# A change to a kernel

A Trainium2 kernel in Tile for eight cores. Each change is traced through the code before it is run; then its result is given, and at the end why.

## The inputs

From the reference program:

~~~python
kernel_name = 'mk_flamingo_gated_d1_seqx_r4_19befd'
~~~

The reference program's inputs, by name, type and shape, before any split over the cores:

~~~text
x: bfloat16 [8, 112, 256]
ctx_768: bfloat16 [8, 375, 192]
g_xattn: bfloat16 [1]
g_ffn: bfloat16 [1]
L0_xattn_Wq: bfloat16 [256, 256]
L0_xattn_bq: bfloat16 [256]
L0_xattn_Wk: bfloat16 [192, 256]
L0_xattn_bk: bfloat16 [256]
L0_xattn_Wv: bfloat16 [192, 256]
L0_xattn_bv: bfloat16 [256]
L0_xattn_Wo: bfloat16 [256, 256]
L0_xattn_bo: bfloat16 [256]
L0_ffn_wg: bfloat16 [256, 8]
L0_ffn_W: bfloat16 [8, 256, 256]
L0_ffn_b: bfloat16 [8, 256]
~~~

## The kernel

This version passes the check below. Lines that stand in the diff are not repeated here, as marked.

~~~python
from concourse import mybir, bass
F32 = mybir.dt.float32
BF = mybir.dt.bfloat16
I32 = mybir.dt.int32
A = mybir.AluOpType
ACT = mybir.ActivationFunctionType
X = mybir.AxisListType.X
CORES = ("core_a", "core_b", "hbm")
# ... lines 9 to 14 stand in the diff
        "ctx_768": (CORES, None, None),
        "L0_ffn_W": (CORES, None, None),
    }
def kernel(tc, ins, outs):
    nc = tc.nc
# ... lines 20 to 301 stand in the diff
~~~

## The check

Each version is built for the chip and then run in the instruction-level simulator with its race detector on. The run must end, and the outputs must be finite and agree with the reference within bounds. A version can fail by a data race, a semaphore race, a deadlock, NaN or inf, wrong values, a read of memory that it has not written, or a refusal by the build. The simulator fills memory that was never written with NaN and refuses most reads of bytes that still belong to an earlier tile. Tile gives a tile its slot at its first write; tiles of one tag take their slots in the order in which the code first writes them, while other ready work may be reordered; a deadlock over slots is found when the kernel is built.

## Change 1, to the kernel above

~~~diff
--- before.py
+++ after.py
@@ -9,6 +9,7 @@
 NT, NK, D, DC, H, HD, E = 112, 375, 256, 192, 16, 16, 8
 KP = 125
 SAFE_SCORE = 60.0
+WARM_MATMULS = 5
 def input_shard_spec():
     return {
         "x": (CORES, None, None),
@@ -20,282 +21,391 @@
     groups = [list(range(8))]
     out = outs[0]
     V, S, G, T = nc.vector, nc.scalar, nc.gpsimd, nc.tensor
-    with tc.sbuf_pool(name="sb", bufs=1) as sb:
+    ET = mybir.EngineType
+    with tc.sbuf_pool(name="sb", bufs=1) as sb, tc.psum_pool(name="ps", bufs=1) as ps, \
+            tc.manual_schedule():
         def t(shape, dt, name):
             return sb.tile(shape, dt, name=name)
+        def misc(shape, dt, name):
+            return ps.tile(shape, dt, name=name, tag="misc", bufs=2)
+        def bank(shape, dt, name):
+            return ps.tile(shape, dt, name=name, tag="aps", bufs=2)
         ctx_sb = t([KP, 3, DC], BF, "ctx_sb")
         x_sb = t([NT, D], BF, "x_sb")
         wk_sb = t([97, 2, D], BF, "wk_sb")
         wv_sb = t([97, 2, D], BF, "wv_sb")
         wq_sb = t([128, 2, D], BF, "wq_sb")
         bq_sb = t([1, D], BF, "bq_sb")
-        wo_pad = t([128, 4, D], BF, "wo_pad")
+        wo_sb = t([128, 2, D], BF, "wo_sb")
+        bo_sb = t([1, D], BF, "bo_sb")
         w_own = t([128, 2, D], BF, "w_own")
         wt_own = t([128, 2, D], BF, "wt_own")
         wt_all = t([128, E, 2, D], BF, "wt_all")
         wg_sb = t([128, 2, E], BF, "wg_sb")
-        b_sb = t([1, E * D], BF, "b_sb")
-        gx_bf = t([NT, 1], BF, "gx_bf")
-        gf_bf = t([NT, 1], BF, "gf_bf")
-        nc.sync.dma_start(out=ctx_sb[:], in_=ins["ctx_768"][0].rearrange("(p c) d -> p c d", c=3))
-        nc.scalar.dma_start(out=x_sb[:], in_=ins["x"][0])
-        wk = ins["L0_xattn_Wk"]
-        wv = ins["L0_xattn_Wv"]
-        nc.sync.dma_start(out=wk_sb[0:96, :, :], in_=wk.rearrange("(c p) n -> p c n", c=2))
+        b_sb = t([E, D], BF, "b_sb")
+        gx_bf = t([128, 1], BF, "gx_bf")
+        gf_bf = t([128, 1], BF, "gf_bf")
+        nc.sync.dma_start(out=x_sb[:], in_=ins["x"][0])
+        nc.scalar.dma_start(out=ctx_sb[:], in_=ins["ctx_768"][0].rearrange("(p c) d -> p c d", c=3))
+        nc.sync.dma_start(out=wk_sb[0:96, :, :], in_=ins["L0_xattn_Wk"].rearrange("(c p) n -> p c n", c=2))
         nc.scalar.dma_start(out=wq_sb[:], in_=ins["L0_xattn_Wq"].rearrange("(c p) n -> p c n", c=2))
         nc.sync.dma_start(out=wk_sb[96:97, 1, :], in_=ins["L0_xattn_bk"][:].unsqueeze(0))
-        nc.scalar.dma_start(out=bq_sb[:], in_=ins["L0_xattn_bq"][:].unsqueeze(0))
-        nc.sync.dma_start(out=wv_sb[0:96, :, :], in_=wv.rearrange("(c p) n -> p c n", c=2))
+        nc.sync.dma_start(out=bq_sb[:], in_=ins["L0_xattn_bq"][:].unsqueeze(0))
+        nc.sync.dma_start(out=wv_sb[0:96, :, :], in_=ins["L0_xattn_Wv"].rearrange("(c p) n -> p c n", c=2))
         nc.sync.dma_start(out=wv_sb[96:97, 1, :], in_=ins["L0_xattn_bv"][:].unsqueeze(0))
-        nc.scalar.dma_start(out=gx_bf[:], in_=ins["g_xattn"][:].unsqueeze(0).broadcast_to([NT, 1]))
-        nc.scalar.dma_start(out=gf_bf[:], in_=ins["g_ffn"][:].unsqueeze(0).broadcast_to([NT, 1]))
+        nc.sync.dma_start(out=gx_bf[:], in_=ins["g_xattn"][:].unsqueeze(0).broadcast_to([128, 1]))
+        nc.sync.dma_start(out=gf_bf[:], in_=ins["g_ffn"][:].unsqueeze(0).broadcast_to([128, 1]))
         nc.sync.dma_start(out=w_own[:], in_=ins["L0_ffn_W"][0].rearrange("(c p) h -> p c h", c=2))
+        nc.sync.dma_start(out=wo_sb[:], in_=ins["L0_xattn_Wo"].rearrange("(c p) n -> p c n", c=2))
+        nc.sync.dma_start(out=bo_sb[:], in_=ins["L0_xattn_bo"][:].unsqueeze(0))
+        nc.sync.dma_start(out=wg_sb[:], in_=ins["L0_ffn_wg"].rearrange("(c p) e -> p c e", c=2))
+        nc.sync.dma_start(out=b_sb[:], in_=ins["L0_ffn_b"][:])
         ident = t([128, 128], BF, "ident")
-        identf = t([128, 128], F32, "identf")
         ones = t([128, 128], BF, "ones")
+        quarter = t([128, 8], BF, "quarter")
         hm = t([128, 8], BF, "hm")
-        hmf = t([128, 8], F32, "hmf")
-        v_aug = t([KP, 3, H, 32], BF, "v_aug")
+        par = t([128, 2], F32, "par")
+        warm = t([128, 512], BF, "warm")
+        v_aug = t([KP, 3, H, 17], BF, "v_aug")
         ctxT = t([97, 2, NK], BF, "ctxT")
-        G.memset(ones[:], 1.0)
+        qblk = t([128, 2, 8, NT], BF, "qblk")
+        dume = t([1, 1], F32, "dume")
+        m2 = t([128, 2], BF, "m2")
+        V.memset(dume[:], 0.0)
+        V.memset(ones[:], 1.0)
+        V.memset(quarter[:], 0.25)
+        V.memset(warm[:], 0.0)
+        V.memset(qblk[:], 0.0)
+        V.memset(ctxT[96:97, 1, :], 1.0)
+        V.memset(v_aug[:, :, :, 16:17], 1.0)
+        V.memset(m2[:], 0.0)
+        mhalf = t([NT, 1], F32, "mhalf")
+        V.memset(mhalf[:], -0.5)
+        S.activation(out=dume[:], in_=dume[:], func=ACT.Exp)
         G.affine_select(out=ident[:], in_=ones[:], pattern=[[-1, 128]], compare_op=A.is_equal,
                         fill=0.0, base=0, channel_multiplier=1)
-        G.affine_select(out=hm[:], in_=ones[:, 0:8], pattern=[[-16, 8]], compare_op=A.is_ge,
+        G.affine_select(out=hm[:], in_=quarter[:], pattern=[[-16, 8]], compare_op=A.is_ge,
                         fill=0.0, base=0, channel_multiplier=1)
         G.affine_select(out=hm[:], in_=hm[:], pattern=[[16, 8]], compare_op=A.is_ge,
                         fill=0.0, base=15, channel_multiplier=-1)
-        G.tensor_scalar(out=hmf[:], in0=hm[:], scalar1=0.25, scalar2=None, op0=A.mult)
-        V.memset(ctxT[96:97, 1, :], 1.0)
-        G.memset(v_aug[:], 1.0)
-        G.memset(wo_pad[:], 0.0)
-        G.tensor_copy(out=identf[:], in_=ident[:])
-        wo_v = ins["L0_xattn_Wo"].rearrange("(g j d) n -> j d g n", g=4, j=4)
-        for j in range(4):
-            nc.sync.dma_start(out=wo_pad[32 * j:32 * j + 16, :, :], in_=wo_v[j])
-        nc.sync.dma_start(out=wo_pad[16:17, 0, :], in_=ins["L0_xattn_bo"][:].unsqueeze(0))
-        nc.sync.dma_start(out=wg_sb[:], in_=ins["L0_ffn_wg"].rearrange("(c p) e -> p c e", c=2))
-        nc.sync.dma_start(out=b_sb[:], in_=ins["L0_ffn_b"].rearrange("e d -> (e d)").unsqueeze(0))
-        iota8 = t([NT, E], F32, "iota8")
-        G.iota(iota8[:], [[1, E]], base=0, channel_multiplier=0, allow_small_or_imprecise_dtypes=True)
-        master = t([NT, 15, NT], BF, "master")
-        G.memset(master[:, 0:7, :], 1.0)
-        G.memset(master[:, 8:15, :], 0.0)
-        G.affine_select(out=master[:, 7, :], in_=ones[0:NT, 0:NT], pattern=[[1, NT]], compare_op=A.is_gt,
-                        fill=0.0, base=0, channel_multiplier=-1)
-        earlier = t([NT, 8, NT], BF, "earlier")
+        def pe_warm(n, width=512):
+            wps = ps.tile([128, 512], F32, name="wps", tag="aps", bufs=2)
+            for _ in range(n):
+                T.matmul(wps[:, 0:width], warm[:, 0:128], warm[:, 0:width], start=True, stop=True)
+        pe_warm(WARM_MATMULS)
+        kT = t([128, 2, NK], BF, "kT")
+        k2 = t([128, 2, NK], BF, "k2")
+        qT = t([128, 2, NT], BF, "qT")
+        q2 = t([128, 2, NT], BF, "q2")
+        expT = t([KP, 12, 448], BF, "expT")
+        attn = t([NT, D], BF, "attn")
+        attnT = t([128, 2, NT], BF, "attnT")
+        rec = t([NT, 4, 4], F32, "rec")
+        xn = t([NT, D], BF, "xn")
+        xc = t([NT, D], BF, "xc")
+        xnT = t([128, 2, NT], BF, "xnT")
+        mm = t([1, 2], F32, "mm")
+        safe = t([1, 1], I32, "safe")
+        def head_cols(w, g):
+            return w.rearrange("p (r g i) -> p g r i", r=4, g=2)[:, g, :, :]
+        st1 = t([NT, 6], F32, "st1")
+        mv1 = t([NT, 2], F32, "mv1")
+        rs1 = t([NT, 1], F32, "rs1")
+        V.bn_stats(out=st1[:], in_=x_sb[:])
+        V.bn_aggr(out=mv1[:], in_=st1[:])
+        V.tensor_scalar(out=rs1[:], in0=mv1[:, 1:2], scalar1=1e-5, scalar2=None, op0=A.add)
+        G.tensor_tensor(out=rs1[:], in0=rs1[:], in1=mhalf[:], op=A.pow)
+        V.tensor_reduce(out=par[:], in_=hm[:].rearrange("p (r a) -> p a r", a=2), axis=X, op=A.add)
         pid = G.partition_id()
-        G.tensor_copy(out=earlier[:], in_=master[:, bass.ds(7 - pid, 8), :])
-        eps = t([NT, 1], F32, "eps")
-        V.memset(eps[:], 1e-5)
-        lnw = t([NT, 1], F32, "lnw")
-        S.activation(out=lnw[:], in_=eps[:], func=ACT.Ln)
+        cps = []
+        for hc in range(2):
+            cp = misc([96, 3, 128], BF, "cps")
+            cps.append(cp)
+            for c in range(3):
+                T.transpose(cp[:, c, 0:KP], ctx_sb[:, c, 96 * hc:96 * hc + 96], ident[0:KP, 0:KP])
+        S.copy(out=ctxT[0:96, 0, :].rearrange("p (c k) -> p c k", c=3), in_=cps[0][:, :, 0:KP])
+        V.tensor_scalar(out=xn[:], in0=x_sb[:], scalar1=mv1[:, 0:1], scalar2=rs1[:], op0=A.subtract, op1=A.mult)
+        V.tensor_copy(out=ctxT[0:96, 1, :].rearrange("p (c k) -> p c k", c=3), in_=cps[1][:, :, 0:KP])
+        xps = bank([128, 2, 128], BF, "xps")
+        for c in range(2):
+            T.transpose(xps[:, c, 0:NT], xn[:, 128 * c:128 * c + 128], ident[0:NT, 0:NT])
+        V.tensor_copy(out=xnT[:], in_=xps[:, :, 0:NT])
+        kps = []
+        def kproj(g):
+            kp = misc([128, NK], F32, "kps")
+            kps.append(kp)
+            T.matmul(kp[:], head_cols(wk_sb[0:96, 0, :], g), ctxT[0:96, 0, :], start=True, stop=False)
+            T.matmul(kp[:], head_cols(wk_sb[0:97, 1, :], g), ctxT[0:97, 1, :], start=False, stop=True)
+        kproj(0)
+        S.copy(out=kT[:, 0, :], in_=kps[0][:])
+        qps = bank([128, 2, NT], F32, "qps")
+        for g in range(2):
+            T.matmul(qps[:, g, :], head_cols(wq_sb[:, 0, :], g), xnT[:, 0, :], start=True, stop=False)
+            T.matmul(qps[:, g, :], head_cols(wq_sb[:, 1, :], g), xnT[:, 1, :], start=False, stop=False)
+            T.matmul(qps[:, g, :], head_cols(bq_sb[:, :], g), ones[0:1, 0:NT], start=False, stop=True)
+        V.tensor_copy(out=qT[:], in_=qps[:])
+        def qmask(r):
+            p = slice(32 * r, 32 * r + 32)
+            for a in range(2):
+                V.tensor_scalar(out=qblk[p, :, 2 * r + a, :], in0=qT[p, :, :], scalar1=par[p, a:a + 1], scalar2=None,
+                                op0=A.mult)
+        qmask(0)
+        kproj(1)
+        V.tensor_copy(out=kT[:, 1, :], in_=kps[1][:])
+        for r in range(1, 4):
+            qmask(r)
+        def vproj(c):
+            vps = misc([KP, D], F32, "vps")
+            ks = slice(KP * c, KP * c + KP)
+            T.matmul(vps[:], ctxT[0:96, 0, ks], wv_sb[0:96, 0, :], start=True, stop=False)
+            T.matmul(vps[:], ctxT[0:97, 1, ks], wv_sb[0:97, 1, :], start=False, stop=True)
+            V.tensor_copy(out=v_aug[:, c, :, 0:16], in_=vps[:].rearrange("p (h d) -> p h d", h=H))
+        def scores(banks):
+            st = ps.tile([KP, 2, 512], F32, name="st", tag="st", bufs=2)
+            for n, b in enumerate(banks):
+                r = b // 3
+                for i in range(2):
+                    g, c = divmod(2 * (b % 3) + i, 3)
+                    T.matmul(st[:, n, 224 * i:224 * i + 224], kT[:, g, KP * c:KP * c + KP],
+                             qblk[:, g, 2 * r:2 * r + 2, :], start=True, stop=True)
+            return st
+        def exps(st, banks):
+            n = len(banks)
+            S.activation(out=expT[:, banks[0]:banks[0] + n, :], in_=st[:, 0:n, 0:448], func=ACT.Exp)
+        def pv_mm(ap, r, j, c):
+            g, a = divmod(j, 2)
+            s = 3 * g + c
+            o = 224 * (s % 2) + a * NT
+            T.matmul(ap[:, j, :], expT[:, 3 * r + s // 2, o:o + NT], v_aug[:, c, 4 * r + j, :],
+                     start=(c == 0), stop=(c == 2))
+        def pv(ap, r):
+            for j in range(4):
+                for c in range(3):
+                    pv_mm(ap, r, j, c)
+        def normalise(ap, r):
+            V.reciprocal(out=rec[:, r, :], in_=ap[:, :, 16])
+            V.tensor_tensor(out=attn[:, 64 * r:64 * r + 64].rearrange("p (j d) -> p j d", j=4), in0=ap[:, :, 0:16],
+                            in1=rec[:, r, :].unsqueeze(2).broadcast_to([NT, 4, 16]), op=A.mult)
+        def attn_transpose(k):
+            tp = misc([128, NT], BF, "tp")
+            T.transpose(tp[:], attn[:, 128 * k:128 * k + 128], ident[0:NT, 0:NT])
+            V.tensor_copy(out=attnT[:, k, :], in_=tp[:])
+        P = [[0], [1, 2], [3, 4], [5, 6], [7, 8], [9, 10], [11]]
+        st = {}
+        st[0] = scores(P[0])
+        exps(st[0], P[0])
+        st[1] = scores(P[1])
+        exps(st[1], P[1])
+        for c in range(3):
+            vproj(c)
+        G.tensor_tensor(out=k2[:], in0=kT[:], in1=kT[:], op=A.mult)
+        G.tensor_tensor(out=q2[:], in0=qT[:], in1=qT[:], op=A.mult)
+        st[2] = scores(P[2])
+        exps(st[2], P[2])
+        st[3] = scores(P[3])
+        exps(st[3], P[3])
+        a0 = bank([NT, 4, 17], F32, "a0")
+        pv(a0, 0)
+        normalise(a0, 0)
+        for hc in range(2):
+            wps = misc([128, 2, 128], BF, "wps")
+            for c in range(2):
+                T.transpose(wps[:, c, :], w_own[:, c, 128 * hc:128 * hc + 128], ident[:])
+            V.tensor_copy(out=wt_own[:, hc, :].rearrange("p (c f) -> p c f", c=2), in_=wps[:])
+        st[4] = scores(P[4])
+        exps(st[4], P[4])
+        nps = misc([128, 8, 8], F32, "nps")
+        for g in range(2):
+            for c in range(3):
+                T.matmul(nps[0:KP, 3 * g + c, :], k2[:, g, KP * c:KP * c + KP], hm[:], start=True, stop=True)
+            T.matmul(nps[0:NT, 6 + g, :], q2[:, g, :], hm[:], start=True, stop=True)
+        V.tensor_reduce(out=m2[0:KP, 0:1], in_=nps[0:KP, 0:6, :], axis=mybir.AxisListType.XY, op=A.max)
+        V.tensor_reduce(out=m2[0:NT, 1:2], in_=nps[0:NT, 6:8, :], axis=mybir.AxisListType.XY, op=A.max)
+        st[5] = scores(P[5])
+        exps(st[5], P[5])
+        a1 = bank([NT, 4, 17], F32, "a1")
+        pv(a1, 1)
+        normalise(a1, 1)
+        mps = misc([1, 2, 128], BF, "mps")
+        for i in range(2):
+            T.transpose(mps[:, i, :], m2[:, i:i + 1], ident[:])
+        V.tensor_reduce(out=mm[:], in_=mps[:], axis=X, op=A.max)
+        V.tensor_scalar(out=safe[:], in0=mm[:, 0:1], scalar1=mm[:, 1:2], scalar2=SAFE_SCORE ** 2,
+                        op0=A.mult, op1=A.is_lt)
+        attn_transpose(0)
+        with tc.collective(replica_groups=groups, shared_outs=[wt_all[:]], sems=1) as cc:
+            inc = cc.remote_dma_broadcast_einops(wt_all[:], wt_own[:], remote_sem=cc.sems[0],
+                                                 repeat="R p c f -> S p R c f")
+            cc.wait_inc(cc.sems[0], inc, acquire=[wt_all[:]])
         tg = []
         for nm, g in (("x", gx_bf), ("f", gf_bf)):
-            e = t([NT, 1], F32, "tg_e" + nm)
+            e = t([128, 1], F32, "tg_e" + nm)
             S.activation(out=e[:], in_=g[:], func=ACT.Exp, scale=2.0)
             V.tensor_scalar(out=e[:], in0=e[:], scalar1=1.0, scalar2=None, op0=A.add)
             V.reciprocal(out=e[:], in_=e[:])
             V.tensor_scalar(out=e[:], in0=e[:], scalar1=-2.0, scalar2=1.0, op0=A.mult, op1=A.add)
             tg.append(e)
         tgx, tgf = tg
-        def layernorm(src, dst, nm):
-            st = t([NT, 6], F32, "st" + nm)
-            mv = t([NT, 2], F32, "mv" + nm)
-            rs = t([NT, 1], F32, "rs" + nm)
-            V.bn_stats(out=st[:], in_=src)
-            V.bn_aggr(out=mv[:], in_=st[:])
-            S.activation(out=rs[:], in_=mv[:, 1:2], func=ACT.Ln, bias=eps[:])
-            S.activation(out=rs[:], in_=rs[:], func=ACT.Exp, scale=-0.5)
-            V.tensor_scalar(out=dst, in0=src, scalar1=mv[:, 0:1], scalar2=rs[:], op0=A.subtract, op1=A.mult)
-        kT = t([128, 2, NK], BF, "kT")
-        k2 = t([128, 2, NK], BF, "k2")
-        qT = t([128, 2, NT], BF, "qT")
-        q2 = t([128, 2, NT], BF, "q2")
-        qblk = t([128, 2, 8, NT], BF, "qblk")
-        expT = t([KP, 12, 4 * NT], BF, "expT")
-        attn = t([128, 4, NT], BF, "attn")
-        xn = t([NT, D], BF, "xn")
-        xnT = t([128, 2, NT], BF, "xnT")
+        wo_t = t([128, 2, D], BF, "wo_t")
+        wo_c = t([128, 2, D], BF, "wo_c")
+        bo_t = t([1, D], BF, "bo_t")
+        bo_c = t([1, D], BF, "bo_c")
+        wom = t([128, 2], F32, "wom")
+        bom = t([1, 1], F32, "bom")
+        V.tensor_scalar(out=wo_t[:], in0=wo_sb[:], scalar1=tgx[:], scalar2=None, op0=A.mult)
+        V.tensor_scalar(out=bo_t[:], in0=bo_sb[:], scalar1=tgx[0:1, :], scalar2=None, op0=A.mult)
+        V.tensor_reduce(out=wom[:], in_=wo_sb[:], axis=X, op=A.add)
+        V.tensor_reduce(out=bom[:], in_=bo_sb[:], axis=X, op=A.add)
+        V.tensor_scalar(out=wom[:], in0=wom[:], scalar1=1.0 / D, scalar2=None, op0=A.mult)
+        V.tensor_scalar(out=bom[:], in0=bom[:], scalar1=1.0 / D, scalar2=None, op0=A.mult)
+        for k in range(2):
+            V.tensor_scalar(out=wo_c[:, k, :], in0=wo_sb[:, k, :], scalar1=wom[:, k:k + 1], scalar2=tgx[:],
+                            op0=A.subtract, op1=A.mult)
+        V.tensor_scalar(out=bo_c[:], in0=bo_sb[:], scalar1=bom[:], scalar2=tgx[0:1, :], op0=A.subtract, op1=A.mult)
+        V.tensor_scalar(out=xc[:], in0=x_sb[:], scalar1=mv1[:, 0:1], scalar2=None, op0=A.subtract)
+        iota8 = t([NT, E], F32, "iota8")
+        master = t([NT, 15, NT], BF, "master")
+        earlier = t([NT, 8, NT], BF, "earlier")
+        G.iota(iota8[:], [[1, E]], base=0, channel_multiplier=0, allow_small_or_imprecise_dtypes=True)
+        G.memset(master[:, 0:7, :], 1.0)
+        G.memset(master[:, 8:15, :], 0.0)
+        G.affine_select(out=master[:, 7, :], in_=ones[0:NT, 0:NT], pattern=[[1, NT]], compare_op=A.is_gt,
+                        fill=0.0, base=0, channel_multiplier=-1)
+        G.tensor_copy(out=earlier[:], in_=master[:, bass.ds(7 - pid, 8), :])
+        st[6] = scores(P[6])
+        exps(st[6], P[6])
+        a2 = bank([NT, 4, 17], F32, "a2")
+        pv(a2, 2)
+        normalise(a2, 2)
+        a3 = bank([NT, 4, 17], F32, "a3")
+        pv(a3, 3)
+        ok = nc.values_load(safe[0:1, 0:1], min_val=0, max_val=1)
+        with tc.If(ok == 0, preferred_fallthrough_block=False):
+            for h in range(H):
+                r, j = divmod(h, 4)
+                g, a = divmod(j, 2)
+                sc = ps.tile([NT, 2, 512], F32, name="sc", tag="st", bufs=2)
+                T.matmul(sc[:, 0, 0:NK], qblk[:, g, 2 * r + a, :], kT[:, g, :], start=True, stop=True)
+                nm = sb.tile([NT, 1], F32, name="nm", tag="nm", bufs=2)
+                pr = sb.tile([NT, NK], BF, name="pr", tag="pr", bufs=2)
+                V.tensor_reduce(out=nm[:], in_=sc[:, 0, 0:NK], axis=X, op=A.max, negate=True)
+                S.activation(out=pr[:], in_=sc[:, 0, 0:NK], func=ACT.Exp, bias=nm[:])
+                pt = misc([128, 3, 128], BF, "pt")
+                for c in range(3):
+                    T.transpose(pt[0:KP, c, 0:NT], pr[:, KP * c:KP * c + KP], ident[0:NT, 0:NT])
+                for c in range(3):
+                    s = 3 * g + c
+                    o = 224 * (s % 2) + a * NT
+                    V.tensor_copy(out=expT[:, 3 * r + s // 2, o:o + NT], in_=pt[0:KP, c, 0:NT])
+            for r in range(3):
+                fa = misc([NT, 4, 17], F32, "fa")
+                pv(fa, r)
+                normalise(fa, r)
+            pv(a3, 3)
+            attn_transpose(0)
+        x1cT = t([128, 2, NT], BF, "x1cT")
         x1 = t([NT, D], F32, "x1")
-        m2 = t([128, 2], F32, "m2")
-        mm = t([1, 2], F32, "mm")
-        safe = t([1, 1], I32, "safe")
-        V.memset(m2[:], 0.0)
-        with tc.psum_pool(name="ps", bufs=1) as ps:
-            def misc(shape, dt, name):
-                return ps.tile(shape, dt, name=name, tag="misc", bufs=3)
-            for hc in range(2):
-                cps = misc([96, 3, 128], BF, "cps")
-                for c in range(3):
-                    T.transpose(cps[:, c, 0:KP], ctx_sb[:, c, 96 * hc:96 * hc + 96], ident[0:KP, 0:KP])
-                cp = V.tensor_copy if hc == 0 else S.copy
-                cp(out=ctxT[0:96, hc, :].rearrange("p (c k) -> p c k", c=3), in_=cps[:, :, 0:KP])
-            layernorm(x_sb[:], xn[:], "1")
-            xps = misc([128, 2, 128], BF, "xps")
-            for c in range(2):
-                T.transpose(xps[:, c, 0:NT], xn[:, 128 * c:128 * c + 128], ident[0:NT, 0:NT])
-            V.tensor_copy(out=xnT[:], in_=xps[:, :, 0:NT])
-            qps = misc([128, 2, NT], F32, "qps")
-            for g in range(2):
-                cs = slice(128 * g, 128 * g + 128)
-                T.matmul(qps[:, g, :], bq_sb[:, cs], ones[0:1, 0:NT], start=True, stop=False)
-                T.matmul(qps[:, g, :], wq_sb[:, 0, cs], xnT[:, 0, :], start=False, stop=False)
-                T.matmul(qps[:, g, :], wq_sb[:, 1, cs], xnT[:, 1, :], start=False, stop=True)
-            V.tensor_copy(out=qT[:], in_=qps[:])
-            for g in range(2):
-                for j in range(8):
-                    V.tensor_scalar(out=qblk[:, g, j, :], in0=qT[:, g, :], scalar1=hmf[:, j:j + 1], scalar2=None,
-                                    op0=A.mult)
-            aps = ps.tile([128, 4, NT], F32, name="aps", tag="aps", bufs=1)
-            for g in range(2):
-                cs = slice(128 * g, 128 * g + 128)
-                kps = misc([128, NK], F32, "kps")
-                T.matmul(kps[:], wk_sb[0:96, 0, cs], ctxT[0:96, 0, :], start=True, stop=False)
-                T.matmul(kps[:], wk_sb[0:97, 1, cs], ctxT[0:97, 1, :], start=False, stop=True)
-                S.copy(out=kT[:, g, :], in_=kps[:])
-            def vproj(c):
-                vps = misc([KP, D], F32, "vps")
-                ks = slice(KP * c, KP * c + KP)
-                T.matmul(vps[:], ctxT[0:96, 0, ks], wv_sb[0:96, 0, :], start=True, stop=False)
-                T.matmul(vps[:], ctxT[0:97, 1, ks], wv_sb[0:97, 1, :], start=False, stop=True)
-                V.tensor_copy(out=v_aug[:, c, :, 0:16], in_=vps[:].rearrange("p (h d) -> p h d", h=H))
-            def exppass(u):
-                st = ps.tile([KP, 2, 512], F32, name="st", tag="st", bufs=2)
-                for i in range(2):
-                    g, c = divmod(u + i, 3)
-                    T.matmul(st[:, i, 0:4 * NT], kT[:, g // 2, KP * c:KP * c + KP],
-                             qblk[:, g // 2, 4 * (g % 2):4 * (g % 2) + 4, :], start=True, stop=True)
-                S.activation(out=expT[:, u:u + 2, :], in_=st[:, :, 0:4 * NT], func=ACT.Exp)
-            sums = t([128, 4, NT], F32, "sums")
-            def pv(g):
-                for j in range(4):
-                    for c in range(3):
-                        T.matmul(aps[32 * j:32 * j + 32, g, :], v_aug[:, c, 4 * g + j, :],
-                                 expT[:, 3 * g + c, j * NT:(j + 1) * NT], start=(c == 0), stop=(c == 2),
-                                 tile_position=(0, 32 * j))
-                V.stream_shuffle(out=sums[:, g, :], in_=aps[:, g, :], mask=[16 + i % 16 for i in range(32)])
-                V.reciprocal(out=sums[:, g, :], in_=sums[:, g, :])
-                V.tensor_tensor(out=attn[:, g, :], in0=aps[:, g, :], in1=sums[:, g, :], op=A.mult)
-            exppass(0)
-            exppass(2)
-            for c in range(3):
-                vproj(c)
-            exppass(4)
-            pv(0)
-            G.tensor_tensor(out=k2[:], in0=kT[:], in1=kT[:], op=A.mult)
-            G.tensor_tensor(out=q2[:], in0=qT[:], in1=qT[:], op=A.mult)
-            nps = misc([128, 8, 8], F32, "nps")
-            for g in range(2):
-                for c in range(3):
-                    T.matmul(nps[0:KP, 3 * g + c, :], k2[:, g, KP * c:KP * c + KP], hm[:], start=True, stop=True)
-                T.matmul(nps[0:NT, 6 + g, :], q2[:, g, :], hm[:], start=True, stop=True)
-            V.tensor_reduce(out=m2[0:KP, 0:1], in_=nps[0:KP, 0:6, :], axis=mybir.AxisListType.XY, op=A.max)
-            V.tensor_reduce(out=m2[0:NT, 1:2], in_=nps[0:NT, 6:8, :], axis=mybir.AxisListType.XY, op=A.max)
-            mps = misc([1, 2, 128], F32, "mps")
-            for i in range(2):
-                T.transpose(mps[:, i, :], m2[:, i:i + 1], identf[:])
-            V.tensor_reduce(out=mm[:], in_=mps[:], axis=X, op=A.max)
-            V.tensor_scalar(out=safe[:], in0=mm[:, 0:1], scalar1=mm[:, 1:2], scalar2=(4 * SAFE_SCORE) ** 2,
-                            op0=A.mult, op1=A.is_lt)
-            exppass(6)
-            pv(1)
-            exppass(8)
-            pv(2)
-            exppass(10)
-            pv(3)
-            for hc in range(2):
-                wps = misc([128, 2, 128], BF, "wps")
-                for c in range(2):
-                    T.transpose(wps[:, c, :], w_own[:, c, 128 * hc:128 * hc + 128], ident[:])
-                V.tensor_copy(out=wt_own[:, hc, :].rearrange("p (c f) -> p c f", c=2), in_=wps[:])
-            ok = nc.values_load(safe[0:1, 0:1], min_val=0, max_val=1)
-            with tc.If(ok == 0, preferred_fallthrough_block=False):
-                for h in range(H):
-                    g, j = divmod(h, 8)
-                    sc = ps.tile([NT, 2, 512], F32, name="sc", tag="st", bufs=2)
-                    T.matmul(sc[:, 0, 0:NK], qblk[:, g, j, :], kT[:, g, :], start=True, stop=True)
-                    nm = sb.tile([NT, 1], F32, name="nm", tag="nm", bufs=2)
-                    pr = sb.tile([NT, NK], BF, name="pr", tag="pr", bufs=2)
-                    V.tensor_reduce(out=nm[:], in_=sc[:, 0, 0:NK], axis=X, op=A.max, negate=True)
-                    S.activation(out=pr[:], in_=sc[:, 0, 0:NK], func=ACT.Exp, bias=nm[:])
-                    pt = misc([128, 3, 128], BF, "pt")
-                    for c in range(3):
-                        T.transpose(pt[0:KP, c, 0:NT], pr[:, KP * c:KP * c + KP], ident[0:NT, 0:NT])
-                    hq = h % 4
-                    V.tensor_copy(out=expT[:, 3 * (h // 4):3 * (h // 4) + 3, hq * NT:(hq + 1) * NT],
-                                  in_=pt[0:KP, :, 0:NT])
-                for g in range(4):
-                    pv(g)
-            ops = misc([NT, D], F32, "ops")
-            for g in range(4):
-                T.matmul(ops[:], attn[:, g, :], wo_pad[:, g, :], start=(g == 0), stop=(g == 3))
-            V.scalar_tensor_tensor(out=x1[:], in0=ops[:], scalar=tgx[:], in1=x_sb[:], op0=A.mult, op1=A.add)
-        with tc.collective(replica_groups=groups, shared_outs=[wt_all[:]], sems=1) as cc:
-            inc = cc.remote_dma_broadcast_einops(wt_all[:], wt_own[:], remote_sem=cc.sems[0],
-                                                 repeat="R p c f -> S p R c f")
-            cc.wait_inc(cc.sems[0], inc, acquire=[wt_all[:]])
-        xn2 = t([NT, D], BF, "xn2")
-        xn2T = t([128, 2, NT], BF, "xn2T")
+        sq = t([NT, D], BF, "sq")
+        ssq = t([NT, 1], F32, "ssq")
+        rs2 = t([NT, 1], F32, "rs2")
         y_sb = t([NT, E, D], BF, "y_sb")
         oh = t([NT, E], BF, "oh")
-        ohf = t([NT, E], F32, "ohf")
+        ohr = t([NT, E], F32, "ohr")
+        ohT = t([E, NT], BF, "ohT")
         oh_all = t([NT, 8, E], BF, "oh_all")
         og = t([NT, E], F32, "og")
-        dg = t([NT, E, NT], BF, "dg")
         mx = t([NT, 8], F32, "mx")
         ix = t([NT, 8], mybir.dt.uint32, "ix")
         ixf = t([NT, 1], F32, "ixf")
-        nmx = t([NT, 1], F32, "nmx")
+        nmr = t([NT, 1], F32, "nmr")
         ex = t([NT, E], F32, "ex")
         es = t([NT, 1], F32, "es")
         coef = t([NT, 1], F32, "coef")
         kj = t([NT, E], F32, "kj")
         fin = t([NT, D], BF, "fin")
         fin_all = t([NT, 8, D], BF, "fin_all")
-        with tc.psum_pool(name="ps2", bufs=1) as ps:
-            layernorm(x1[:], xn2[:], "2")
-            xps2 = ps.tile([128, 2, 128], BF, name="xps2")
+        normalise(a3, 3)
+        x1cT_ps = misc([128, 2, NT], F32, "x1cT_ps")
+        def outT(k):
             for c in range(2):
-                T.transpose(xps2[:, c, 0:NT], xn2[:, 128 * c:128 * c + 128], ident[0:NT, 0:NT])
-            V.tensor_copy(out=xn2T[:], in_=xps2[:, :, 0:NT])
-            lg = ps.tile([NT, E], F32, name="lg")
+                cs = slice(128 * c, 128 * c + 128)
+                if k == 0:
+                    T.matmul(x1cT_ps[:, c, :], xc[:, cs], ident[0:NT, 0:NT], start=True, stop=False)
+                    T.matmul(x1cT_ps[:, c, :], bo_c[:, cs], ones[0:1, 0:NT], start=False, stop=False)
+                T.matmul(x1cT_ps[:, c, :], wo_c[:, k, cs], attnT[:, k, :], start=False, stop=(k == 1))
+        def outN(o, k, xx, bb, ww):
+            if k == 0:
+                T.matmul(o[:], ident[0:NT, 0:NT], xx[:], start=True, stop=False)
+                T.matmul(o[:], ones[0:1, 0:NT], bb[:], start=False, stop=False)
+            T.matmul(o[:], attnT[:, k, :], ww[:, k, :], start=False, stop=(k == 1))
+        outT(0)
+        attn_transpose(1)
+        x1c_ps = bank([NT, D], F32, "x1c_ps")
+        outN(x1c_ps, 0, xc, bo_c, wo_c)
+        outT(1)
+        V.tensor_copy(out=x1cT[:], in_=x1cT_ps[:])
+        outN(x1c_ps, 1, xc, bo_c, wo_c)
+        S.activation(out=sq[:], in_=x1c_ps[:], func=ACT.Square, accum_out=ssq[:])
+        x1_ps = bank([NT, D], F32, "x1_ps")
+        outN(x1_ps, 0, x_sb, bo_t, wo_t)
+        lg = misc([NT, E], F32, "lg")
+        for c in range(2):
+            T.matmul(lg[:], x1cT[:, c, :], wg_sb[:, c, :], start=(c == 0), stop=(c == 1))
+        outN(x1_ps, 1, x_sb, bo_t, wo_t)
+        V.max(out=mx[:], in_=lg[:])
+        V.max_index(out=ix[:], in_max=mx[:], in_values=lg[:])
+        V.tensor_copy(out=ixf[:], in_=ix[:, 0:1])
+        V.tensor_scalar(out=oh[:], in0=iota8[:], scalar1=ixf[:], scalar2=None, op0=A.is_equal)
+        G.tensor_scalar(out=ssq[:], in0=ssq[:], scalar1=1e-5 * D, scalar2=None, op0=A.add)
+        G.tensor_tensor(out=rs2[:], in0=ssq[:], in1=mhalf[:], op=A.pow)
+        with tc.collective(replica_groups=groups, shared_outs=[oh_all[:]], sems=1) as cc:
+            inc = cc.remote_dma_broadcast_einops(oh_all[:], oh[:], remote_sem=cc.sems[0],
+                                                 repeat="R p e -> S p R e")
+            cc.wait_inc(cc.sems[0], inc, acquire=[oh_all[:]])
+        S.copy(out=x1[:], in_=x1_ps[:])
+        V.tensor_scalar(out=ohr[:], in0=oh[:], scalar1=rs2[:], scalar2=16.0, op0=A.mult, op1=A.mult)
+        V.tensor_scalar(out=nmr[:], in0=mx[:, 0:1], scalar1=rs2[:], scalar2=-16.0, op0=A.mult, op1=A.mult)
+        V.tensor_scalar(out=rs2[:], in0=rs2[:], scalar1=16.0, scalar2=None, op0=A.mult)
+        yps = [ps.tile([NT, 2, 512], F32, name="yps", tag="st", bufs=2) for _ in range(2)]
+        def ymm(b):
             for c in range(2):
-                T.matmul(lg[:], xn2T[:, c, :], wg_sb[:, c, :], start=(c == 0), stop=(c == 1))
-            V.max(out=mx[:], in_=lg[:])
-            V.max_index(out=ix[:], in_max=mx[:], in_values=lg[:])
-            V.tensor_copy(out=ixf[:], in_=ix[:, 0:1])
-            V.tensor_scalar(out=oh[:], in0=iota8[:], scalar1=ixf[:], scalar2=None, op0=A.is_equal)
-            with tc.collective(replica_groups=groups, shared_outs=[oh_all[:]], sems=1) as cc:
-                inc = cc.remote_dma_broadcast_einops(oh_all[:], oh[:], remote_sem=cc.sems[0],
-                                                     repeat="R p e -> S p R e")
-                cc.wait_inc(cc.sems[0], inc, acquire=[oh_all[:]])
-            V.tensor_copy(out=ohf[:], in_=oh[:])
-            V.tensor_scalar(out=nmx[:], in0=mx[:, 0:1], scalar1=-1.0, scalar2=None, op0=A.mult)
-            S.activation(out=ex[:], in_=lg[:], func=ACT.Exp, bias=nmx[:], accum_out=es[:])
-            V.reciprocal(out=es[:], in_=es[:])
-            V.tensor_scalar(out=og[:], in0=oh[:], scalar1=es[:], scalar2=tgf[:], op0=A.mult, op1=A.mult)
-            for e2 in range(4):
-                yps = ps.tile([NT, 2 * D], F32, name="yps", tag="yps", bufs=2)
-                for c in range(2):
-                    T.matmul(yps[:], xn2T[:, c, :], wt_all[:, 2 * e2:2 * e2 + 2, c, :], start=(c == 0), stop=False)
-                T.matmul(yps[:], ones[0:1, 0:NT], b_sb[:, 2 * D * e2:2 * D * e2 + 2 * D], start=False, stop=True)
-                cp = S.copy if e2 % 2 == 0 else V.tensor_copy
-                cp(out=y_sb[:, 2 * e2:2 * e2 + 2, :].rearrange("p e f -> p (e f)"), in_=yps[:])
-            sel = ps.tile([NT, D], F32, name="sel")
-            for e in range(E):
-                eng = V if e % 2 == 0 else G
-                eng.tensor_scalar(out=dg[:, e, :], in0=ident[0:NT, 0:NT], scalar1=ohf[:, e:e + 1], scalar2=None,
-                                  op0=A.mult)
-            for e in range(E):
-                T.matmul(sel[:], dg[:, e, :], y_sb[:, e, :], start=(e == 0), stop=(e == 7))
-            loc = ps.tile([NT, E], F32, name="loc")
-            for r in range(8):
-                T.matmul(loc[:], earlier[:, r, :], oh_all[:, r, :], start=(r == 0), stop=(r == 7))
-            V.scalar_tensor_tensor(out=kj[:], in0=loc[:], scalar=float(NT), in1=og[:], op0=A.is_lt, op1=A.mult,
-                                   accum_out=coef[:])
-            V.scalar_tensor_tensor(out=fin[:], in0=sel[:], scalar=coef[:], in1=x1[:], op0=A.mult, op1=A.add)
-            with tc.collective(replica_groups=groups, shared_outs=[fin_all[:]], sems=1) as cc:
-                inc = cc.remote_dma_broadcast_einops(fin_all[:], fin[:], remote_sem=cc.sems[0],
-                                                     repeat="R p f -> S p R f")
-                cc.wait_inc(cc.sems[0], inc, acquire=[fin_all[:]])
-            nc.sync.dma_start(out=out.rearrange("b s d -> s b d"), in_=fin_all[:])
+                T.matmul(yps[b // 2][:, b % 2, :], x1cT[:, c, :], wt_all[:, 2 * b:2 * b + 2, c, :], start=(c == 0),
+                         stop=(c == 1))
+        def yact(b):
+            for e in range(2):
+                S.activation(out=y_sb[:, 2 * b + e, :], in_=yps[b // 2][:, b % 2, 256 * e:256 * e + 256],
+                             func=ACT.Identity, scale=ohr[:, 2 * b + e:2 * b + e + 1])
+        def yvec(b):
+            V.tensor_tensor(out=y_sb[:, 2 * b:2 * b + 2, :], in0=yps[b // 2][:, b % 2, :].rearrange("p (e f) -> p e f", e=2),
+                            in1=ohr[:, 2 * b:2 * b + 2].unsqueeze(2).broadcast_to([NT, 2, D]), op=A.mult)
+        ymm(0)
+        yact(0)
+        ymm(1)
+        yvec(1)
+        otp = misc([E, NT], BF, "otp")
+        T.transpose(otp[:], oh[:], ident[0:NT, 0:NT])
+        S.copy(out=ohT[:], in_=otp[:])
+        S.activation(out=ex[:], in_=lg[:], func=ACT.Exp, scale=rs2[:], bias=nmr[:], accum_out=es[:])
+        ymm(2)
+        yact(2)
+        ymm(3)
+        yvec(3)
+        V.reciprocal(out=es[:], in_=es[:])
+        V.tensor_scalar(out=og[:], in0=oh[:], scalar1=es[:], scalar2=tgf[0:NT, :], op0=A.mult, op1=A.mult)
+        sel = bank([NT, D], F32, "sel")
+        T.matmul(sel[:], ohT[:], b_sb[:], start=True, stop=False)
+        for e in (0, 1, 2, 3, 4, 5):
+            T.matmul(sel[:], ident[0:NT, 0:NT], y_sb[:, e, :], start=False, stop=False)
+        loc = misc([NT, E], F32, "loc")
+        for r in range(8):
+            T.matmul(loc[:], earlier[:, r, :], oh_all[:, r, :], start=(r == 0), stop=(r == 7))
+        for e in (6, 7):
+            T.matmul(sel[:], ident[0:NT, 0:NT], y_sb[:, e, :], start=False, stop=(e == 7))
+        V.scalar_tensor_tensor(out=kj[:], in0=loc[:], scalar=float(NT), in1=og[:], op0=A.is_lt, op1=A.mult,
+                               accum_out=coef[:])
+        V.scalar_tensor_tensor(out=fin[:], in0=sel[:], scalar=coef[:], in1=x1[:], op0=A.mult, op1=A.add)
+        with tc.collective(replica_groups=groups, shared_outs=[fin_all[:]], sems=1) as cc:
+            inc = cc.remote_dma_broadcast_einops(fin_all[:], fin[:], remote_sem=cc.sems[0],
+                                                 repeat="R p f -> S p R f")
+            cc.wait_inc(cc.sems[0], inc, acquire=[fin_all[:]])
+        nc.sync.dma_start(out=out.rearrange("b s d -> s b d"), in_=fin_all[:])
~~~

### Trace

1. The diff, in order.
- Constant `WARM_MATMULS`.
- A PSUM pool opened once under `tc.manual_schedule()`, with tags `misc` (2), `aps` (2), `st` (2 tiles of two banks).
- Loads: `wo_sb`, `bo_sb`, `b_sb` [8,256], gates on 128 partitions.
- Constants: `quarter`, `hm` at 0.25, `par`, `warm`, `v_aug` with 17 columns, zeroed `qblk`.
- `pe_warm`; first LayerNorm with `pow`; ctx and x transposes.
- `head_cols` projections; `qmask`.
- `scores`/`exps`, and `pv`/`normalise` with queries on partitions; safety bound.
- Broadcast of `wt_own` moved earlier; `wo_t`, `wo_c`, `bo_t`, `bo_c`, `xc`.
- Fallback `If` rewritten.
- Output projection as `outT`/`outN` into `x1cT_ps`, `x1c_ps`, `x1_ps`.
- Gate, expert products scaled by `ohr`, `sel`, `loc`, final broadcast.

2. PSUM space. `misc` holds at most 375*4 = 1500 B, one bank, times 2. `aps` holds [128,512] F32 = 2048 B, one bank, times 2. `st` is 4096 B, two banks, times 2. The sum is 2+2+4 = 8 banks, exactly the memory.

3. Can tag rotation stop the fixed schedule? `misc`: `cps0`, `cps1`, `kps0` (after the copy of `cps0`), `kps1` (after the copy of `cps1`), three `vps`, two `wps`, `nps`, `mps`, `tp`; each is read before the second next is written. Later `x1cT_ps`, `tp`, `lg`, `otp`, `loc`: `lg` comes after `V.tensor_copy(out=x1cT[:]...)`, and `loc` comes after the `ex` activation that last reads `lg`. `aps`: warm `wps`, `xps`, `qps`, `a0`, `a1`, `a2`, `a3`, `x1c_ps`, `x1_ps`, `sel`. `x1_ps` needs `a3`, whose `normalise(a3, 3)` is earlier; `sel` needs `x1c_ps`, read by the Square earlier. `st`: `yps[0]` and `yps[1]` follow `st[6]` or the fallback's `sc`, all read already. No wait points forward in the code.

4. Head layout. `head_cols` takes columns 64r+32g+i to partition 32r+i of group g, so head 4r+2g+a sits on partitions 32r+16a. `par[p,a]` is the sum over r of `hm`, that is 0.25 where (p//16)%2 = a. `qmask(r)` writes only partitions 32r..32r+31 of columns 2r, 2r+1; the rest come from `V.memset(qblk[:], 0.0)`. `pv` uses `v_aug[:, c, 4 * r + j, :]` with j = 2g+a: the same head.

5. Exponential slots. Bank b=0, i=0,1: (g,c) = (0,0),(0,1). b=1: (0,2),(1,0). b=11: r=3, (1,1),(1,2). `pv_mm` with s=3g+c reads slot 3r+s//2 at offset 224*(s%2)+a*112, which agrees. `pv(a0,0)` needs banks 0..2, written by P[0], P[1]; `pv(a1,1)` needs 3..5, by P[2], P[3]; `pv(a2,2)` needs 6..8, by P[3], P[4]; `pv(a3,3)` needs 9..11, by P[5], P[6]. Every bank is written first.

6. Unwritten bytes? `m2` is zeroed before its partial writes. Column 16 of `v_aug` is set by memset and 0:16 by three `vproj`. `nps` is read only over 0:KP and 0:NT. `cps` is read only over 0:125. `expT` and `attn` are filled before use. `wt_all` is acquired by the wait before `ymm`.

7. Safety bound: both norms carry 0.25, so the product is |k|²|q|²/16, compared with 60². That is the scaled score bound, consistent with q multiplied by 0.25.

8. Operands: GpSimd touches only SBUF (`k2`, `q2`, `rs1`, `ssq`). Transposes write bf16 tiles from bf16 inputs. `y_sb` takes `y` from two-bank tiles, 512 F32 per matmul, one bank each.

9. Accumulation groups that share a bank. In `qps`, g=0 runs start, middle, stop before g=1 starts. In `pv`, c=0,1,2 finish for j before j+1 starts. `nps` groups are single matmuls. A later start clears bits, yet nothing is added to the finished columns, so data stays intact.

10. Is `x1cT_ps` the same? Its shape is [128,2,112] F32 = 896 B, one bank, with both halves in it. `outT(0)` runs:
- c=0: `xc` with `start=True` on columns 0..111, then `bo_c`, then `wo_c[:,0,0:128]`, with `stop=(k == 1)` false.
- c=1: `T.matmul(x1cT_ps[:, c, :], xc[:, cs], ... start=True, stop=False)` on columns 112..223, then two more.

Then `attn_transpose(1)`, `outN(x1c_ps, 0, ...)`, and `outT(1)`: c=0 adds `wo_c[:,1,0:128]` with `start=False`, then c=1 likewise.

The c=0 group is still open when c=1 issues its start. The Trainium skill's PSUM page states that the first matmul flag clears the written bits of the whole 2 KiB bank over the quadrants written, and that a later matmul without it overwrites where the bit is clear. Both outputs cover 128 partitions, so all four quadrants are cleared.

11. Values by hand: after c=1 starts, bits of columns 0..111 are 0. In `outT(1)`, c=0 overwrites. Columns 0..111 end as only `wo_c[:,1,0:128]^T * attnT[:,1,:]`; the `xc` term, the bias and the k=0 heads are lost. c=1 keeps its bits from its own three matmuls and adds correctly. So `x1cT[:, 0, :]`, the first 128 channels, lacks the residual itself.

12. Does anything hide it? `lg` sums `x1cT[:, 0, :] * wg_sb[:, 0, :]` over c, so the logits lose most of one half and the argmax changes for many tokens. `ymm` uses the same `x1cT`, so expert outputs are wrong even where the choice holds. `rs2` comes from the correct `x1c_ps`, a different bank, so nothing rescales. The values stay finite and carry no read of unwritten data. A near-zero `g_ffn` could mask the effect in `fin`.

13. The other interleaved groups: `x1c_ps`, `x1_ps`, `lg` and `sel` each own one bank and one group, so `outN(x1_ps, 1, ...)` after `lg` adds properly.

14. Weighing: slots, space and first writes hold. The cleared bits in `x1cT_ps` follow from PE program order, so they occur on every schedule. The forecast is finite outputs that disagree with the reference.

Verdict before the run: it gives wrong values (chance of passing: 5 in 100).

### Result

The version was refused by the build.

~~~text
AssertionError: matmul: the stationary operand (lhsT) lowers to [[512, 96], [64, 4], [1, 32]], which must be a [K, M] pattern with exactly one free dimension (got 3 dims including the partition dim); slice or rearrange lhsT so its free dims merge (the compiler back end: "RHS AP can only have one free dimension")
~~~

## Trying a fix

The build rejects lhsT [[512, 96], [64, 4], [1, 32]]: 96 partitions of `wk_sb` with row 2*256 = 512, then two free dims. The added `head_cols` causes it: for each g it takes r=0..3 at step 64, each a run of 32, and steps of 64 cannot merge with runs of 32. `kproj(0)` meets it first; the second `wk_sb` operand, both `wq_sb` operands and `bq_sb` share the slip. A repair can supply the same column order contiguously. Regrouping on chip keeps the loads and head layout; `wk_sb` row 96 of chunk 0 is unwritten, so copies run per chunk and skip it. Step 10's separate fault in `x1cT_ps` is mended too, by finishing c=0 before c=1 starts.

~~~diff
--- before.py
+++ after.py
@@ -107,6 +107,13 @@
         mm = t([1, 2], F32, "mm")
         safe = t([1, 1], I32, "safe")
+        wk_p = t([97, 2, D], BF, "wk_p")
+        wq_p = t([128, 2, D], BF, "wq_p")
+        bq_p = t([1, D], BF, "bq_p")
+        def regroup(dst, src):
+            for g in range(2):
+                G.tensor_copy(out=dst[:, 128 * g:128 * g + 128].rearrange("p (r i) -> p r i", r=4),
+                              in_=src.rearrange("p (r g i) -> p g r i", r=4, g=2)[:, g, :, :])
         def head_cols(w, g):
-            return w.rearrange("p (r g i) -> p g r i", r=4, g=2)[:, g, :, :]
+            return w[:, 128 * g:128 * g + 128]
         st1 = t([NT, 6], F32, "st1")
         mv1 = t([NT, 2], F32, "mv1")
@@ -118,4 +125,9 @@
         V.tensor_reduce(out=par[:], in_=hm[:].rearrange("p (r a) -> p a r", a=2), axis=X, op=A.add)
         pid = G.partition_id()
+        regroup(wk_p[0:96, 0, :], wk_sb[0:96, 0, :])
+        regroup(wk_p[0:97, 1, :], wk_sb[0:97, 1, :])
+        for c in range(2):
+            regroup(wq_p[:, c, :], wq_sb[:, c, :])
+        regroup(bq_p[:, :], bq_sb[:, :])
         cps = []
         for hc in range(2):
@@ -135,13 +147,13 @@
             kp = misc([128, NK], F32, "kps")
             kps.append(kp)
-            T.matmul(kp[:], head_cols(wk_sb[0:96, 0, :], g), ctxT[0:96, 0, :], start=True, stop=False)
-            T.matmul(kp[:], head_cols(wk_sb[0:97, 1, :], g), ctxT[0:97, 1, :], start=False, stop=True)
+            T.matmul(kp[:], head_cols(wk_p[0:96, 0, :], g), ctxT[0:96, 0, :], start=True, stop=False)
+            T.matmul(kp[:], head_cols(wk_p[0:97, 1, :], g), ctxT[0:97, 1, :], start=False, stop=True)
         kproj(0)
         S.copy(out=kT[:, 0, :], in_=kps[0][:])
         qps = bank([128, 2, NT], F32, "qps")
         for g in range(2):
-            T.matmul(qps[:, g, :], head_cols(wq_sb[:, 0, :], g), xnT[:, 0, :], start=True, stop=False)
-            T.matmul(qps[:, g, :], head_cols(wq_sb[:, 1, :], g), xnT[:, 1, :], start=False, stop=False)
-            T.matmul(qps[:, g, :], head_cols(bq_sb[:, :], g), ones[0:1, 0:NT], start=False, stop=True)
+            T.matmul(qps[:, g, :], head_cols(wq_p[:, 0, :], g), xnT[:, 0, :], start=True, stop=False)
+            T.matmul(qps[:, g, :], head_cols(wq_p[:, 1, :], g), xnT[:, 1, :], start=False, stop=False)
+            T.matmul(qps[:, g, :], head_cols(bq_p[:, :], g), ones[0:1, 0:NT], start=False, stop=True)
         V.tensor_copy(out=qT[:], in_=qps[:])
         def qmask(r):
@@ -327,11 +339,11 @@
         normalise(a3, 3)
         x1cT_ps = misc([128, 2, NT], F32, "x1cT_ps")
-        def outT(k):
+        def outT():
             for c in range(2):
                 cs = slice(128 * c, 128 * c + 128)
-                if k == 0:
-                    T.matmul(x1cT_ps[:, c, :], xc[:, cs], ident[0:NT, 0:NT], start=True, stop=False)
-                    T.matmul(x1cT_ps[:, c, :], bo_c[:, cs], ones[0:1, 0:NT], start=False, stop=False)
-                T.matmul(x1cT_ps[:, c, :], wo_c[:, k, cs], attnT[:, k, :], start=False, stop=(k == 1))
+                T.matmul(x1cT_ps[:, c, :], xc[:, cs], ident[0:NT, 0:NT], start=True, stop=False)
+                T.matmul(x1cT_ps[:, c, :], bo_c[:, cs], ones[0:1, 0:NT], start=False, stop=False)
+                for k in range(2):
+                    T.matmul(x1cT_ps[:, c, :], wo_c[:, k, cs], attnT[:, k, :], start=False, stop=(k == 1))
         def outN(o, k, xx, bb, ww):
             if k == 0:
@@ -339,9 +351,8 @@
                 T.matmul(o[:], ones[0:1, 0:NT], bb[:], start=False, stop=False)
             T.matmul(o[:], attnT[:, k, :], ww[:, k, :], start=False, stop=(k == 1))
-        outT(0)
         attn_transpose(1)
         x1c_ps = bank([NT, D], F32, "x1c_ps")
         outN(x1c_ps, 0, xc, bo_c, wo_c)
-        outT(1)
+        outT()
         V.tensor_copy(out=x1cT[:], in_=x1cT_ps[:])
         outN(x1c_ps, 1, xc, bo_c, wo_c)
~~~

Every projection now has a contiguous 128-column stationary slice in the same head order, and each `x1cT_ps` half finishes before the next start. The three new tiles take at most 2560 bytes per partition. In `misc`, `tp` now precedes `x1cT_ps`; each tile's readers still come before its slot's next writer. Ten short GpSimd copies have two free dims. The main risk is another build refusal that the first hid, such as over `pow` or the fallback arm. Chance of passing: 68 in 100.

The patched version passed the check.

The run confirms that the patched version builds and matches the reference; it was not run on a chip. The patch cures the refusal, but no run tested the `x1cT_ps` hunk alone. The K and Q projections now wait for the GpSimd copies of their own weights and bias, and the k=0 products of `outT` no longer run ahead of `attn_transpose(1)`. "Every projection now has a contiguous 128-column stationary slice" is false: the K and Q projections do, but `vproj` takes 125 columns of `ctxT` and `outN` takes 112 columns of `attnT`.

## Why change 1 failed

The deciding rule comes from the message: a stationary operand has its partitions and one free dimension. Two free dimensions, each of more than one element, merge only when the outer step equals the inner step times the inner count, here 1 * 32 against 64. The old kernel met this with plain slices such as `wk_sb[0:96, 0, cs]`, 128 adjacent columns each. The same view could stand as source of a GpSimd copy, which takes two free dimensions.

On a chip. The build refuses this version, so no program exists and nothing reaches a chip.

The trace in hindsight. Step 8 went wrong. It listed GpSimd placement, transpose dtypes and bank size, and never tested the shape of any `lhsT`. Step 4 had the column formula 64r+32g+i, but used it only for head placement.

Steps 10 and 11 describe a second fault that the build never reached, and no run shows it alone. It rests on the Trainium skill's PSUM page: the second `start=True` clears the first half's bits while its group is open. The patched version does not have it, since c=0 runs through both k before c=1 starts. Step 14 forecast finite outputs from that fault, which is false for this version: the build refused it before there was any value.

To carry over. When a change replaces a contiguous stationary slice of a matmul with a rearranged view, write out its [step, count] pairs and check that the free ones merge into a single dimension. Do this before judging the values the matmul would produce.
